# A change to a kernel

A Trainium2 kernel in raw Bass. Each change is traced through the code before it is run; then its result is given, and at the end why.

## The inputs

From the reference program:

~~~python
kernel_name = 'mk_vit_tower_postln_d1_tok_img512_r4_b3beee'
~~~

The reference program's inputs, by name, type and shape:

~~~text
x: float32 [128, 64, 64, 3]
L0_tok_conv_w: float32 [16, 16, 15, 128]
L0_tok_conv_b: float32 [128]
L0_tok_gamma: float32 [128]
L0_tok_beta: float32 [128]
L0_tok_dense_w: float32 [128, 128]
L0_tok_dense_b: float32 [128]
L0_attn_w_qkv: float32 [384, 128]
L0_attn_w_o: float32 [128, 128]
L0_ffn_Wr: float32 [128, 4]
L0_ffn_br: float32 [4]
L0_ffn_Wgate: float32 [4, 128, 4]
L0_ffn_bgate: float32 [4, 4]
L0_ffn_W1: float32 [16, 128, 512]
L0_ffn_W3: float32 [16, 128, 512]
L0_ffn_W2: float32 [16, 512, 128]
~~~

## The kernel

This version passes the check below. Parts that the changes do not touch are left out, as marked.

~~~python
from contextlib import ExitStack
import concourse.bass as bass
from concourse import mybir
ALU = mybir.AluOpType
ACT = mybir.ActivationFunctionType
AX = mybir.AxisListType
F32 = mybir.dt.float32
I32 = mybir.dt.int32
U32 = mybir.dt.uint32
P = 128
D = 128
TOKENS = 2048
QT = 512
NQ = TOKENS // QT
TPQ = QT // P
# ... lines 16 to 21 left out
G = 4
EPG = 4
E = G * EPG
GR = G + 1
HID = 512
HC = HID // P
TILES = TOKENS // P
CH = 8
RIM = 96
CAP = TOKENS + P
DUMMY = E * CAP
ROWS = DUMMY + 4 * P
META = E + 1
ROW = D + META
WEXP = 2 * HID + HC * D
# ... lines 37 to 41 left out
def build_program(nc, xmain, xrim, taps, wrim, conv_b, gamma, beta, dense_w, dense_b, wqkv_t,
                  wo_t, wroute, broute, wexp,
                  lists, sums_even, sums_odd, out):
    sums = [sums_even, sums_odd]
    ctx = ExitStack()
    with ctx:
        def sb(name, shape, dt=F32):
            return ctx.enter_context(nc.sbuf_tensor(name, shape, dt))
# ... lines 50 to 56 stand in the diff
        PT, X1T, CNT = bank[6], bank[6], bank[6]
        H0T, LG, CTXT = bank[7], bank[7], bank[7]
        ident = sb("ident", [P, P])
        wall = sb("wall", [P, E * WEXP])
        half = E // 2 * WEXP
        xcol = wall[:, half:half + 2 * CH * QT].rearrange("p (s c t) -> p s c t", s=2, c=CH)
        tapsum = wall[:, half + 2 * CH * QT:half + 2 * CH * QT + 30 * D].rearrange(
            "p (a c d) -> p a c d", a=5, c=6)
        wconv = sb("wconv", [P, CH, D])
        convb = sb("convb", [P, 1])
        gam = sb("gam", [P, 1])
        bet = sb("bet", [P, 1])
        dw = sb("dw", [P, D])
        dbcol = sb("dbcol", [P, 1])
        dbrow = sb("dbrow", [P, D])
        wqkv = sb("wqkv", [P, 3 * D])
# ... lines 73 to 80 stand in the diff
        half_ = sb("half_", [P, TILES], I32)
        newton = sb("newton", [P, TILES])
        st6b = sb("st6b", [P, TILES // 2, 6])
        mvb = sb("mvb", [P, TILES // 2, 2])
        rstdb = sb("rstdb", [P, TILES])
# ... lines 86 to 93 stand in the diff
        vT = sb("vT", [P, QT])
        kblk = sb("kblk", [P, HEADS, QT])
        vblkT = sb("vblkT", [P, HEADS, QT])
# ... lines 97 to 104 left out
        res = sb("res", [P, TPQ, D])
        rows = sb("rows", [P, TILES, ROW])
        x1 = rows[:, :, 0:D]
        x1T = sb("x1T", [P, QT])
        R = TPQ * GR
        lg = sb("lg", [P, R, 4])
        lmax = sb("lmax", [P, R])
        lsh = sb("lsh", [P, R, 4])
        lex = sb("lex", [P, R, 4])
        lsum = sb("lsum", [P, R])
# ... lines 115 to 127 stand in the diff
        mask = sb("mask", [P, R, 4])
        mp = sb("mp", [P, R, 4])
        msum = sb("msum", [P, R])
        mrec = sb("mrec", [P, R])
        wn = sb("wn", [P, R, 4])
# ... lines 133 to 139 stand in the diff
        taken = sb("taken", [P, K, TPQ])
        place = sb("place", [P, K, TPQ])
        idx = sb("idx", [P, NQ, K * TPQ], I32)
# ... lines 143 to 156 left out
        tail_row = sb("tail_row", [1, E], I32)
# ... lines 158 to 162 left out
        filler = sb("filler", [P, ROW])
# ... lines 164 to 168 left out
        warm = sb("warm", [P, 1])
# ... lines 170 to 174 left out
        ident_ok = sem("ident_ok")
        pool_c = sem("pool_c")
        wconv_ok = sem("wconv_ok")
        conv_ok = sem("conv_ok")
        yct_ok = sem("yct_ok")
        ytok_ok = sem("ytok_ok")
# ... lines 181 to 189 stand in the diff
        v_ps = sem("v_ps")
        q_ok = sem("q_ok")
        k_ok = sem("k_ok")
# ... lines 193 to 206 left out
        x1_ok = sem("x1_ok")
        x1t_ps = sem("x1t_ps")
        x1t_ok = sem("x1t_ok")
        lg_ps = sem("lg_ps")
        lsh_ok = sem("lsh_ok")
        lex_ok = sem("lex_ok")
        dve_s = sem("dve_s")
        w_in = sem("w_in")
        init_done = sem("init_done")
        filler_ok = sem("filler_ok")
        sel_ok = sem("sel_ok")
        count_ps = sem("count_ps")
        idx_ok = sem("idx_ok")
        scattered = sem("scattered")
        tcol_ok = sem("tcol_ok")
        trow_ps = sem("trow_ps")
        table_ok = sem("table_ok")
        tails = sem("tails")
# ... lines 225 to 228 left out
        added = [sem("added0"), sem("added1")]
# ... lines 230 to 246 left out
        def _(sp):
            sp.dma_start(tapsum[:, :, :, :], taps).then_inc(dma_w, 16)
            sp.dma_start(wconv[0:RIM, 6:8, :], wrim).then_inc(dma_w, 16)
            def load_x(q, slot):
# ... lines 251 to 257 stand in the diff
                sp.wait_ge(sc_ps, q)
                for h in range(HEADS):
                    sp.dma_start(kblk[DK * h:DK * (h + 1), h, :],
                                 kT[DK * h:DK * (h + 1), :]).then_inc(kblk_in, 16)
                sp.wait_ge(v_ok, q + 1)
                sp.wait_ge(vt_ps, 8 * q)
                for h in range(HEADS):
                    sp.dma_start(vblkT[DK * h:DK * (h + 1), h, :],
# ... lines 266 to 286 stand in the diff
            sp.wait_ge(scattered, 16 * K * TILES)
            def load_tile(i, s):
                at = sp.value_load(place_row[0:1, bass.ds(i, 1)], min_val=0, max_val=ROWS - P)
                sp.dma_start(xin[:, s, :], lists[bass.ds(at, P), 0:D]).then_inc(xtile_in[s], 16)
                sp.dma_start(meta[:, bass.ds(i * META, META)], lists[bass.ds(at, P), D:ROW]).then_inc(xtile_in[s], 16)
# ... lines 292 to 294 left out
            with sp.Fori(0, npairs) as j:
                for s in range(2):
                    sp.wait_ge(xt_ps, j * 2 + (s + 1))
                    load_tile(j * 2 + (s + 2), s)
            sp.wait_ge(xt_ps, npairs * 2 + 1)
            load_tile(npairs * 2 + 2, 0)
            H = TILES // 2
            for a in range(2):
                sp.wait_ge(added[a], npairs * 16 + 16)
# ... lines 304 to 307 left out
            for h in range(2):
                sp.wait_ge(fin_ok, h + 1)
                sp.wait_ge(fin_act, h + 1)
                sp.dma_start(out[:, h * H:(h + 1) * H, :], acc[:, 0, h * H:(h + 1) * H, :]).then_inc(out_done, 16)
            sp.wait_ge(out_done, 32)
        @block.gpsimd
        def _(pool):
            pool.memset(ident[:, :], 0.0).then_inc(pool_c, 1)
            pool.wait_ge(pool_c, 1)
            pool.affine_select(out=ident[:, :], in_=ident[:, :], compare_op=ALU.not_equal, fill=1.0,
                               base=0, pattern=[[-1, P]], channel_multiplier=1).then_inc(ident_ok, 1)
            pool.memset(filler[:, :], 0.0).then_inc(filler_ok, 1)
            pool.wait_ge(filler_ok, 1)
            pool.iota(filler[:, ROW - 1:ROW].bitcast(I32), pattern=[[0, 1]], base=TOKENS,
# ... lines 322 to 334 stand in the diff
                                  (steps16[:, :], [[P, TILES + 1]], 0)):
                pool.iota(dst, pattern=pat, base=0, channel_multiplier=mul,
                          allow_small_or_imprecise_dtypes=True).then_inc(ident_ok, 1)
            pool.memset(kblk[:, :, :], 0.0).then_inc(zeros, 1)
            pool.memset(vblkT[:, :, :], 0.0).then_inc(zeros, 1)
            pool.memset(qT[:, QT:QT + IMG], 0.0).then_inc(zeros, 1)
            pool.memset(pT[:, QT:QT + IMG], 0.0).then_inc(zeros, 1)
            for q in range(NQ):
                pool.wait_ge(idx_ok, q + 1)
                for k in range(K):
                    for t in range(TPQ):
                        pool.indirect_dma_start(
                            out=lists, out_offset=bass.IndirectOffsetOnAxis(
# ... lines 348 to 361 stand in the diff
                for s in range(2):
                    pool.wait_ge(yw_ok, j * 2 + (s + 2))
                    pool.wait_ge(added[s], j * 16 + 16)
                    pool.wait_ge(carried, j * 2 + (s + 1))
                    pool.tensor_tensor(waited[:, s:s + 1], mark[:, :], mark[:, :], ALU.add).then_inc(carried, 1)
                    pool.indirect_dma_start(
                        out=sums[s], out_offset=bass.IndirectOffsetOnAxis(ap=ids[:, s:s + 1].bitcast(U32), axis=0),
                        in_=yw[:, s, :], in_offset=None, bounds_check=TOKENS + P - 1,
                        compute_op=ALU.add).then_inc(added[s], 16)
        @block.scalar
        def _(ac):
# ... lines 373 to 408 stand in the diff
                ac.activation(vT[:, :].rearrange("p (m i) -> p i m", i=IPQ),
                              VB[:, :].rearrange("p (i m) -> p i m", m=IMG), ACT.Copy).then_inc(v_ok, 1)
                ac.wait_ge(q_ps, q + 1)
                ac.activation(qT[:, 0:QT], QB[:, :], ACT.Copy, scale=SCALE).then_inc(q_ok, 1)
            def values(q, fills):
                for f in fills:
                    ac.wait_ge(vt_ps, 8 * q + f + 1)
# ... lines 416 to 455 stand in the diff
            def silu_of(n, s):
                ac.wait_ge(up_ps, n + 1)
                ac.activation(act[:, s, :], bank[2 * s][:, :], ACT.Silu).then_inc(act_ok, 1)
            def gut_of(n, s):
                ac.wait_ge(gut_ps, n + 1)
# ... lines 461 to 466 stand in the diff
            gut_of(0, 0)
            with ac.Fori(0, npairs) as j:
                for s in range(2):
                    silu_of(j * 2 + (s + 2), s)
                    gut_of(j * 2 + (s + 1), 1 - s)
            for h in range(2):
                ac.wait_ge(shift_ok, h + 1)
                for t in range(h * 8 + 4, h * 8 + 8):
                    last = ac.activation(acc[:, 0, t, :], acc[:, 0, t, :], ACT.Identity, bias=shift[:, t:t + 1],
                                         scale=rstdb[:, t:t + 1])
# ... lines 477 to 483 stand in the diff
                c[0] += 1
            def settled():
                dve.wait_ge(dve_s, c[0])
# ... lines 487 to 489 left out
            step(nc.vector.tensor_tensor(tp[2], tp[2], tp[3], ALU.add))
            settled()
            step(nc.vector.tensor_tensor(wconv[:, 0:6, :], wconv[:, 0:6, :], tp[4], ALU.add))
# ... lines 493 to 499 stand in the diff
                for t in range(n):
                    step(nc.vector.bn_stats(st[:, t, :], src(t)))
# ... lines 502 to 505 left out
            def rsqrt(y, var, eps, n):
# ... lines 507 to 513 left out
                for _ in range(3):
# ... lines 515 to 518 left out
                    step(nc.vector.scalar_tensor_tensor(out=y, in0=w, scalar=1.5, in1=y, op0=ALU.add, op1=ALU.mult))
                    settled()
            def patch_norm(q):
# ... lines 522 to 536 stand in the diff
                s3 = [SC[h][:, :].rearrange("p (a m) -> p a m", m=IMG) for h in range(2)]
                for h in range(2):
                    step(nc.vector.tensor_reduce(smax[:, h * NH:(h + 1) * NH], s3[h], AX.X, ALU.max))
                settled()
                for h in range(2):
                    last = nc.vector.tensor_tensor(
                        sc[:, h * NH:(h + 1) * NH, :], s3[h],
                        smax[:, h * NH:(h + 1) * NH].unsqueeze(2).to_broadcast([P, NH, IMG]), ALU.subtract)
                last.then_inc(sh_ok, 1)
            def normalize_probs(q):
# ... lines 547 to 551 left out
                nc.vector.tensor_tensor(sc[:, :, :], sc[:, :, :],
                                        srec[:, :].unsqueeze(2).to_broadcast([P, NB * HEADS, IMG]),
# ... lines 554 to 568 stand in the diff
                lv = LG[:, 0:TPQ * GR * 4].rearrange("p (t c) -> p t c", c=GR * 4)
                step(nc.vector.tensor_tensor(lg[:, :, :].rearrange("p (t g) e -> p t (g e)", g=GR), lv,
# ... lines 571 to 574 left out
                nc.vector.tensor_tensor(lsh[:, :, :], lg[:, :, :], b4(lmax), ALU.subtract).then_inc(lsh_ok, 1)
            def router_weights(q):
# ... lines 577 to 580 left out
                settled()
                step(nc.vector.tensor_tensor(gp[:, :, :], lex[:, :, :], b4(lrec), ALU.mult))
# ... lines 583 to 608 stand in the diff
                step(nc.vector.tensor_tensor(kept[:, :, :], second[:, :, :], b4(keep2), ALU.mult))
                settled()
# ... lines 611 to 633 left out
                nc.vector.tensor_tensor(s4(sel), over_e(mk), mk[:, :, 1:GR, :], ALU.mult).then_inc(sel_ok, 1)
                for k, (a, b) in enumerate(((fi, fi), (fi, ke), (ke, fi), (ke, ke))):
                    step(nc.vector.tensor_tensor(s4(pick[:, k]), over_e(a), b[:, :, 1:GR, :], ALU.mult))
                settled()
# ... lines 638 to 652 stand in the diff
                    te(picked), te(pick),
                    pos[:, :, :].rearrange("p t e -> p (t e)").unsqueeze(1).to_broadcast([P, K, TPQ * E]), ALU.mult))
# ... lines 655 to 657 left out
                step(nc.vector.tensor_reduce(place[:, :, :], picked[:, :, :, :], AX.X, ALU.add))
                settled()
# ... lines 660 to 684 stand in the diff
                                         steps16[:, :].unsqueeze(1).to_broadcast([P, E, TILES + 1]), ALU.is_gt))
            settled()
# ... lines 687 to 702 left out
            nc.vector.scalar_tensor_tensor(out=tcol[:, 3:4], in0=tmp4[:, 1:2], scalar=float(P), in1=tmp4[:, 0:1],
                                           op0=ALU.mult, op1=ALU.add).then_inc(tcol_ok, 1)
# ... lines 705 to 711 stand in the diff
            npairs = dve.value_load(pairs[0:1, 0:1], min_val=1, max_val=40)
            def put_xt(i, s):
                dve.wait_ge(xt_ps, i + 1)
                nc.vector.tensor_copy(xT[:, s, :], bank[7][:, 0:P]).then_inc(xt_ok, 1)
            def gated(i, s):
                dve.wait_ge(act_ok, i + 1)
                nc.vector.tensor_tensor(gu[:, s, :, :].rearrange("p c t -> p (c t)"), act[:, s, :],
                                        bank[2 * s + 1][:, :], ALU.mult).then_inc(gu_ok, 1)
# ... lines 720 to 726 left out
            with dve.Fori(0, npairs) as j:
                for s in range(2):
# ... lines 729 to 736 left out
                    dve.wait_ge(added[s], j * 16 + 16)
# ... lines 738 to 740 left out
                    nc.vector.tensor_scalar(yw[:, s, :], bank[6][:, 0:D],
                                            meta[:, bass.ds((j * 2 + s) * META + e, 1)], None,
                                            ALU.mult).then_inc(yw_ok, 1)
            H = TILES // 2
            for h in range(2):
# ... lines 746 to 752 left out
                nc.vector.scalar_tensor_tensor(out=shift[:, h * H:(h + 1) * H], in0=mvb[:, :, 0], scalar=-1.0,
                                               in1=r, op0=ALU.mult, op1=ALU.mult).then_inc(shift_ok, 1)
                for t in range(H // 2):
                    i = h * H + t
                    last = nc.vector.tensor_scalar(acc[:, 0, i, :], acc[:, 0, i, :], mvb[:, t, 0:1],
                                                   rstdb[:, i:i + 1], ALU.subtract, ALU.mult)
                last.then_inc(fin_ok, 1)
        @block.tensor
# ... lines 761 to 776 stand in the diff
                for t in range(TPQ):
                    last = T.transpose(dst[:, t * P:(t + 1) * P], src(t), ident[:, :])
                return last
            tile = lambda a: (lambda t: a[:, t * P:(t + 1) * P])
            of_image = lambda a, i: a[:, :, :].rearrange("p h t -> p (h t)")[:, i:HEADS * QT:IPQ]
            held = ident[:, :].rearrange("p (c m) -> p c m", m=2 * IMG)[:, :, 0:IMG]
# ... lines 783 to 810 stand in the diff
                pe.wait_ge(v_ok, q + 1)
                pe.wait_ge(zeros, 4)
                for i in range(IPQ):
                    j, c = i // 4, i % 4
                    last = T.matmul(SC[j // 4][32 * c:32 * c + 32, (j % 4) * P:(j % 4 + 1) * P],
                                    qT[:, i * IMG:i * IMG + 32], kblk[:, :, i * IMG:(i + 1) * IMG],
                                    start=True, stop=True)
                last.then_inc(sc_ps, 1)
            def value_fills(q, fills):
                for f in fills:
                    if f == 0:
                        pe.wait_ge(vblk_in, 128 * (q + 1))
                    if f >= 2:
                        pe.wait_ge(vt_act, 8 * q + f - 1)
                    for i in range(4 * f, 4 * f + 4):
                        last = T.transpose(VT[f % 2][:, (i % 4) * D:(i % 4 + 1) * D],
                                           of_image(vblkT, i), ident[:, :])
                    last.then_inc(vt_ps, 1)
            def probs_back(q):
                pe.wait_ge(pn_ok, q + 1)
                for j in range(NB):
                    last = T.matmul(b3(PT[:, j * 64:(j + 1) * 64]),
                                    sc[:, j * HEADS:(j + 1) * HEADS, :].rearrange("p h m -> p (h m)"), held,
                                    start=True, stop=True)
                last.then_inc(pt_ps, 1)
            def context(q):
                pe.wait_ge(pt_ok, q + 1)
                pe.wait_ge(vt_act, 8 * q + 8)
                for i in range(IPQ):
                    j, c = i // 4, i % 4
                    last = T.matmul(CTX[j // 4][32 * c:32 * c + 32, (j % 4) * P:(j % 4 + 1) * P],
                                    pT[:, i * IMG:i * IMG + 32], vblk[:, i, :], start=True, stop=True)
                    if i % 16 == 15:
                        last.then_inc(ctx_ps, 1)
            def context_back(q):
                if q:
                    pe.wait_ge(lsh_ok, q)
                for j in range(NB):
                    pe.wait_ge(ctx_act, 2 * q + j // 4 + 1)
                    last = T.matmul(b3(CTXT[:, j * 64:(j + 1) * 64]), ctxs[:, j, :], held,
                                    start=True, stop=True)
# ... lines 852 to 864 stand in the diff
            def router(q):
                pe.wait_ge(x1t_ok, q + 1)
                for t in range(TPQ):
                    last = T.matmul(LG[:, t * GR * 4:(t + 1) * GR * 4], x1T[:, t * P:(t + 1) * P], wr[:, :],
                                    start=True, stop=True)
# ... lines 870 to 909 stand in the diff
            pe.wait_ge(tcol_ok, 1)
            T.matmul(CNT[0:1, 0:P], tcol[:, 2:3], ident[:, :], start=True, stop=True)
            T.matmul(CNT[0:1, P:2 * P], tcol[:, 3:4], ident[:, :], start=True, stop=True).then_inc(trow_ps, 1)
            pe.wait_ge(table_ok, 1)
            pe.wait_ge(w_in, 16 * E)
            npairs = pe.value_load(pairs[0:1, 0:1], min_val=1, max_val=40)
            def x_transpose(i, s, loads):
                pe.wait_ge(xtile_in[s], loads)
                T.transpose(bank[7][:, 0:P], xin[:, s, :], ident[:, :]).then_inc(xt_ps, 1)
# ... lines 919 to 924 left out
            def hidden_transpose(i, s):
                pe.wait_ge(gu_ok, i + 1)
                for c4 in range(HC):
                    last = T.transpose(bank[4 + s][:, c4 * P:(c4 + 1) * P], gu[:, s, c4, :], ident[:, :])
                last.then_inc(gut_ps, 1)
            def down(i, s):
# ... lines 931 to 936 left out
                last.then_inc(y_ps, 1)
# ... lines 938 to 955 left out
def host_layout(x, conv_w):
# ... lines 957 to 959 left out
    B = x.shape[0]
    S = 16
# ... lines 962 to 967 left out
    rows = np.stack([xp[:, 0:64:S, 1:65], xp[:, 17:66:S, 1:65]])
    rows = rows.reshape(2, B, 4, 4, S, 3).transpose(0, 4, 5, 1, 2, 3).reshape(RIM, NQ, QT)
# ... lines 970 to 987 left out
    wroute = np.concatenate([g["L0_ffn_Wr"], g["L0_ffn_Wgate"].transpose(1, 0, 2).reshape(D, 16)], axis=1)
# ... lines 989 to 1003 left out
    args.append(nc.dram_tensor("lists", (ROWS, ROW), F32, kind="Internal").ap())
# ... lines 1005 to 1011 left out
~~~

## The check

Each version is built for the chip and then run in the instruction-level simulator with its race detector on. The run must end, and the outputs must be finite and agree with the reference within bounds. A version can fail by a data race, a semaphore race, a deadlock, NaN or inf, wrong values, a read of memory that it has not written, or a refusal by the build. The simulator fills memory that was never written with NaN and refuses most reads of bytes that still belong to an earlier tile. The race detector takes semaphore waits and drains, with what follows from them, as order. Queue order serves between TensorE's matmuls and transposes, except in the row-tile case below; on another engine it does not order a compute instruction's write after an earlier compute instruction's read, whatever the distance. It also counts as data races, when nothing orders them, two engines on one PSUM bank and 32-partition quadrant, reads included; two matmuls from different row tiles of one tiling mode into one bank and quadrant; and two Pool instructions in which different Q7 cores both read or both write the same 16 partitions, the cores being counted from each operand's start partition. A wait on an engine's compute instruction covers its earlier compute instructions. Most reads of SBUF or PSUM bytes last written under another tensor's name are refused, padding included.

## Change 1, to the kernel above

~~~diff
--- before.py
+++ after.py
@@ -50,7 +50,8 @@
         def sem(name):
             return ctx.enter_context(nc.semaphore(name))
         bank = [ctx.enter_context(nc.psum_tensor(f"bank{i}", [P, 512], F32)) for i in range(8)]
-        CONV, NORM, QB = bank[0], bank[0], bank[0]
+        NORM, QB = bank[0], bank[0]
+        CONV = [bank[0], bank[2], bank[0], bank[0]]
         TOKM, ATT = bank[1], bank[1]
         VT, CTX = bank[2:4], bank[2:4]
         SC, KB, VB = bank[4:6], bank[4], bank[5]
@@ -73,8 +74,7 @@
         wo = sb("wo", [P, D])
         wr = sb("wr", [P, GR * 4])
         br = sb("br", [P, GR * 4])
-        tril = sb("tril", [P, 4, 4])
-        ycT = sb("ycT", [P, QT])
+        ycT = sb("ycT", [P, 2, QT])
         st6 = sb("st6", [P, TPQ, 6])
         mv = sb("mv", [P, TPQ, 2])
         rstd = sb("rstd", [P, TPQ])
@@ -86,8 +86,8 @@
         shift = sb("shift", [P, TILES])
         veps = sb("veps", [P, TILES])
         yn = sb("yn", [P, TPQ, D])
-        yT = sb("yT", [P, QT])
-        h0 = sb("h0", [P, 2, TPQ, D])
+        yT = sb("yT", [P, 2, QT])
+        pshift = sb("pshift", [P, TPQ])
         h0T = sb("h0T", [P, QT])
         qT = sb("qT", [P, QT + IMG])
         kT = sb("kT", [P, QT])
@@ -115,13 +115,11 @@
         lrec = sb("lrec", [P, R])
         gp = sb("gp", [P, R, 4])
         gt = sb("gt", [P, R, 4, 4])
-        eq = sb("eq", [P, R, 4, 4])
+        top2 = sb("top2", [P, R, 4])
         rank = sb("rank", [P, R, 4])
         first = sb("first", [P, R, 4])
         second = sb("second", [P, R, 4])
         psec = sb("psec", [P, R, 4])
-        p1 = sb("p1", [P, R])
-        p2 = sb("p2", [P, R])
         cum = sb("cum", [P, R])
         keep2 = sb("keep2", [P, R])
         kept = sb("kept", [P, R, 4])
@@ -133,7 +131,7 @@
         sel = sb("sel", [P, TPQ, E])
         before = sb("before", [P, P])
         ones = sb("ones", [P, P])
-        base = sb("base", [P, TPQ + 1, E])
+        base = sb("base", [P, NQ + 1, E])
         pos = sb("pos", [P, TPQ, E])
         pick = sb("pick", [P, K, TPQ, E])
         picked = sb("picked", [P, K, TPQ, E])
@@ -181,9 +179,11 @@
         yn_ok = sem("yn_ok")
         ynt_ok = sem("ynt_ok")
         yt_ok = sem("yt_ok")
-        h0_ps = sem("h0_ps")
         h0t_ps = sem("h0t_ps")
-        h0_ok = sem("h0_ok")
+        pstat_ok = sem("pstat_ok")
+        res_ok = sem("res_ok")
+        astat_ok = sem("astat_ok")
+        x1_dve = sem("x1_dve")
         h0t_ok = sem("h0t_ok")
         q_ps = sem("q_ps")
         k_ps = sem("k_ps")
@@ -251,7 +251,16 @@
                 sp.dma_start(xcol[:, slot, 0:6, :], xmain[q]).then_inc(x_in[slot], 16)
                 sp.dma_start(xcol[0:RIM, slot, 6:8, :], xrim[q]).then_inc(x_in[slot], 16)
             load_x(0, 0)
+            for dst, src in ((dw, dense_w), (wqkv, wqkv_t), (wo, wo_t)):
+                sp.dma_start(dst[:, :], src).then_inc(dma_c, 16)
             load_x(1, 1)
+            def load_experts(first, last):
+                for e in range(first, last):
+                    sp.dma_start(wall[:, e * WEXP:(e + 1) * WEXP], wexp[e]).then_inc(w_in, 16)
+            load_experts(0, 2)
+            for q in range(2, NQ):
+                sp.wait_ge(conv_ok, q - 1)
+                load_x(q, q % 2)
             def blocks(q):
                 sp.wait_ge(zeros, 2)
                 sp.wait_ge(k_ok, q + 1)
@@ -266,21 +275,31 @@
                                  vT[DK * h:DK * (h + 1), :]).then_inc(vblk_in, 16)
             def keep_rows(q):
                 sp.wait_ge(x1_ok, q + 1)
+                if q == NQ - 1:
+                    sp.wait_ge(x1_dve, 1)
                 sp.dma_start(sums_even[0:TOKENS, :].rearrange("(p t) d -> p t d", t=TILES)[:, q * TPQ:(q + 1) * TPQ, :],
                              rows[:, q * TPQ:(q + 1) * TPQ, 0:D]).then_inc(init_done, 16)
-            for q in range(NQ):
-                blocks(q)
-                if q + 2 < NQ:
-                    sp.wait_ge(conv_ok, q + 1)
-                    load_x(q + 2, q % 2)
-                if q:
-                    keep_rows(q - 1)
+            blocks(0)
+            load_experts(2, 6)
+            blocks(1)
+            sp.wait_ge(filler_ok, 2)
+            sp.dma_start(sums_odd.rearrange("(n p) d -> p n d", p=P),
+                         filler[:, 0:D].unsqueeze(1).to_broadcast([P, TILES + 1, D])).then_inc(init_done, 16)
+            sp.dma_start(sums_even[TOKENS:TOKENS + P, :], filler[:, 0:D]).then_inc(init_done, 16)
+            sp.dma_start(lists[DUMMY:ROWS, :].rearrange("(n p) d -> p n d", p=P),
+                         filler[:, :].unsqueeze(1).to_broadcast([P, 4, ROW])).then_inc(init_done, 16)
+            load_experts(6, 8)
             sp.wait_ge(conv_ok, NQ)
-            for e in range(E // 2, E):
-                sp.dma_start(wall[:, e * WEXP:(e + 1) * WEXP], wexp[e]).then_inc(w_in, 16)
-            keep_rows(NQ - 1)
+            load_experts(8, 11)
+            keep_rows(0)
+            blocks(2)
+            load_experts(11, E)
+            keep_rows(1)
+            blocks(3)
+            keep_rows(2)
+            keep_rows(3)
             sp.wait_ge(table_ok, 1)
-            with sp.Fori(0, E) as e:
+            with sp.Fori(0, E // 2) as e:
                 at = sp.value_load(tail_row[0:1, bass.ds(e, 1)], min_val=0, max_val=DUMMY - P)
                 sp.dma_start(lists[bass.ds(at, P), :], filler[:, :]).then_inc(tails, 16)
             sp.wait_ge(tails, 16 * E)
@@ -322,13 +341,9 @@
                       channel_multiplier=1).then_inc(filler_ok, 1)
             pool.iota(rows[:, :, ROW - 1:ROW].bitcast(I32), pattern=[[1, TILES], [0, 1]], base=0,
                       channel_multiplier=TILES).then_inc(ident_ok, 1)
-            pool.memset(tril[:, :, :], 1.0).then_inc(pool_c, 1)
-            pool.wait_ge(pool_c, 2)
-            pool.affine_select(out=tril[:, :, :], in_=tril[:, :, :], compare_op=ALU.is_gt, fill=0.0,
-                               base=0, pattern=[[1, 4], [-1, 4]], channel_multiplier=0).then_inc(ident_ok, 1)
             pool.memset(ones[:, :], 1.0).then_inc(ident_ok, 1)
             pool.memset(before[:, :], 1.0).then_inc(pool_c, 1)
-            pool.wait_ge(pool_c, 3)
+            pool.wait_ge(pool_c, 2)
             pool.affine_select(out=before[:, :], in_=before[:, :], compare_op=ALU.is_gt, fill=0.0,
                                base=0, pattern=[[1, P]], channel_multiplier=-1).then_inc(ident_ok, 1)
             for dst, pat, mul in ((tile_no[:, :], [[0, 1]], 1), (firsts[:, :], [[CAP, E]], 0),
@@ -348,14 +363,16 @@
                                 ap=idx[:, q, k * TPQ + t:k * TPQ + t + 1].bitcast(U32), axis=0),
                             in_=rows[:, q * TPQ + t, :], in_offset=None,
                             bounds_check=ROWS - 1, oob_is_err=False).then_inc(scattered, 16)
+                if q == NQ - 2:
+                    pool.wait_ge(init_done, 16 * (3 + NQ - 1))
+                    for s in range(2):
+                        pool.indirect_dma_start(
+                            out=sums[s], out_offset=bass.IndirectOffsetOnAxis(
+                                ap=filler[:, ROW - 1:ROW].bitcast(U32), axis=0),
+                            in_=filler[:, 0:D], in_offset=None, bounds_check=TOKENS + P - 1,
+                            compute_op=ALU.add).then_inc(added[s], 16)
             pool.memset(mark[:, :], 0.0).then_inc(carried, 1)
             pool.wait_ge(init_done, 16 * (3 + NQ))
-            for s in range(2):
-                pool.indirect_dma_start(
-                    out=sums[s], out_offset=bass.IndirectOffsetOnAxis(
-                        ap=filler[:, ROW - 1:ROW].bitcast(U32), axis=0),
-                    in_=filler[:, 0:D], in_offset=None, bounds_check=TOKENS + P - 1,
-                    compute_op=ALU.add).then_inc(added[s], 16)
             pool.wait_ge(table_ok, 1)
             npairs = pool.value_load(pairs[0:1, 0:1], min_val=1, max_val=40)
             with pool.Fori(0, npairs) as j:
@@ -373,36 +390,45 @@
             for dst, src in ((convb[:, :], conv_b), (gam[:, :], gamma), (bet[:, :], beta),
                              (dbcol[:, :], dense_b)):
                 ac.dma_start(dst, src.rearrange("(p a) -> p a", a=1)).then_inc(dma_c, 16)
-            for dst, src in ((dw, dense_w), (wqkv, wqkv_t), (wo, wo_t), (wr, wroute)):
-                ac.dma_start(dst[:, :], src).then_inc(dma_c, 16)
+            ac.dma_start(wr[:, :], wroute).then_inc(dma_c, 16)
             ac.dma_start(dbrow[:, :], dense_b.partition_broadcast(P)).then_inc(dma_c, 16)
             ac.dma_start(br[:, :], broute.partition_broadcast(P)).then_inc(dma_c, 16)
-            for e in range(E // 2):
-                ac.dma_start(wall[:, e * WEXP:(e + 1) * WEXP], wexp[e]).then_inc(w_in, 16)
-            ac.wait_ge(filler_ok, 2)
-            ac.dma_start(sums_odd.rearrange("(n p) d -> p n d", p=P),
-                         filler[:, 0:D].unsqueeze(1).to_broadcast([P, TILES + 1, D])).then_inc(init_done, 16)
-            ac.dma_start(sums_even[TOKENS:TOKENS + P, :], filler[:, 0:D]).then_inc(init_done, 16)
-            ac.dma_start(lists[DUMMY:ROWS, :].rearrange("(n p) d -> p n d", p=P),
-                         filler[:, :].unsqueeze(1).to_broadcast([P, 4, ROW])).then_inc(init_done, 16)
+            ac.wait_ge(ident_ok, 1)
+            ac.activation(warm[:, 0:1], ident[:, 0:1], ACT.Exp)
             ac.wait_ge(dma_c, 160)
             def conv_out(q):
                 ac.wait_ge(conv_ok, q + 1)
-                if q:
-                    ac.wait_ge(ytok_ok, q)
-                ac.activation(ycT[:, :], CONV[:, :], ACT.Identity, bias=convb[:, 0:1]).then_inc(yct_ok, 1)
+                if q > 1:
+                    ac.wait_ge(ytok_ok, q - 1)
+                ac.activation(ycT[:, q % 2, :], CONV[q][:, :], ACT.Identity, bias=convb[:, 0:1]).then_inc(yct_ok, 1)
+            def patch_normed(q):
+                ac.wait_ge(pstat_ok, q + 1)
+                for t in range(TPQ):
+                    last = ac.activation(yn[:, t, :], TOKM[:, t * P:(t + 1) * P], ACT.Identity,
+                                         bias=pshift[:, t:t + 1], scale=rstd[:, t:t + 1])
+                last.then_inc(yn_ok, 1)
+            def attention_normed(q, tiles):
+                ac.wait_ge(astat_ok, q + 1)
+                for t in tiles:
+                    last = ac.activation(x1[:, q * TPQ + t, :], res[:, t, :], ACT.Identity,
+                                         bias=shift[:, t:t + 1], scale=rstdb[:, t:t + 1])
+                last.then_inc(x1_ok, 1)
+            def x1_turned_out(q):
+                ac.wait_ge(x1t_ps, q + 1)
+                ac.activation(x1T[:, :], X1T[:, :], ACT.Copy).then_inc(x1t_ok, 1)
             def normed(q):
                 ac.wait_ge(ynt_ok, q + 1)
-                ac.activation(yT[:, :], NORM[:, :], ACT.Identity, bias=bet[:, 0:1],
+                ac.activation(yT[:, q % 2, :], NORM[:, :], ACT.Identity, bias=bet[:, 0:1],
                               scale=gam[:, 0:1]).then_inc(yt_ok, 1)
             def embedded(q):
                 ac.wait_ge(h0t_ps, q + 1)
                 ac.activation(h0T[:, :], H0T[:, :], ACT.Identity, bias=dbcol[:, 0:1]).then_inc(h0t_ok, 1)
-            def keys_values(q):
+            def keys_out(q):
                 ac.wait_ge(k_ps, q + 1)
                 if q:
                     ac.wait_ge(kblk_in, 128 * q)
                 ac.activation(kT[:, :], KB[:, :], ACT.Copy).then_inc(k_ok, 1)
+            def values_queries_out(q):
                 ac.wait_ge(v_ps, q + 1)
                 if q:
                     ac.wait_ge(vblk_in, 128 * q)
@@ -416,40 +442,47 @@
                     ac.activation(vblk[:, 4 * f:4 * f + 4, :], VT[f % 2][:, :].rearrange("p (i d) -> p i d", d=D),
                                   ACT.Copy).then_inc(vt_act, 1)
             conv_out(0)
+            patch_normed(0)
+            conv_out(1)
             normed(0)
             embedded(0)
-            keys_values(0)
-            conv_out(1)
+            keys_out(0)
+            values_queries_out(0)
+            patch_normed(1)
+            conv_out(2)
             for q in range(NQ):
-                if q:
-                    ac.wait_ge(x1t_ps, q)
-                    ac.activation(x1T[:, :], X1T[:, :], ACT.Copy).then_inc(x1t_ok, 1)
                 values(q, (0, 1))
+                if q:
+                    attention_normed(q - 1, range(TPQ))
+                    x1_turned_out(q - 1)
+                values(q, (2, 3))
                 ac.wait_ge(sh_ok, q + 1)
                 ac.activation(sc[:, :, :], sc[:, :, :], ACT.Exp).then_inc(exp_ok, 1)
+                values(q, (4, 5, 6, 7))
+                if q and q + 1 < NQ:
+                    patch_normed(q + 1)
                 if q:
                     ac.wait_ge(lsh_ok, q)
                     ac.activation(lex[:, :, :], lsh[:, :, :], ACT.Exp).then_inc(lex_ok, 1)
-                values(q, (2, 3))
                 if q + 1 < NQ:
                     normed(q + 1)
-                values(q, (4, 5, 6, 7))
-                if q + 1 < NQ:
                     embedded(q + 1)
+                if q == 0:
+                    conv_out(3)
                 ac.wait_ge(pt_ps, q + 1)
                 ac.activation(pT[:, 0:QT], PT[:, :], ACT.Copy).then_inc(pt_ok, 1)
                 if q + 1 < NQ:
-                    keys_values(q + 1)
+                    keys_out(q + 1)
                 for h in range(2):
                     ac.wait_ge(ctx_ps, 2 * q + h + 1)
                     ac.activation(ctxs[:, 4 * h:4 * h + 4, :], CTX[h][:, :].rearrange("p (j d) -> p j d", d=D),
                                   ACT.Copy).then_inc(ctx_act, 1)
+                if q + 1 < NQ:
+                    values_queries_out(q + 1)
                 ac.wait_ge(ctxt_ps, q + 1)
                 ac.activation(ctxT[:, :], CTXT[:, :], ACT.Copy).then_inc(ctx_ok, 1)
-                if q + 2 < NQ:
-                    conv_out(q + 2)
-            ac.wait_ge(x1t_ps, NQ)
-            ac.activation(x1T[:, :], X1T[:, :], ACT.Copy).then_inc(x1t_ok, 1)
+            attention_normed(NQ - 1, (2, 3))
+            x1_turned_out(NQ - 1)
             ac.wait_ge(lsh_ok, NQ)
             ac.activation(lex[:, :, :], lsh[:, :, :], ACT.Exp).then_inc(lex_ok, 1)
             ac.activation(warm[:, 0:1], convb[:, 0:1], ACT.Silu)
@@ -461,6 +494,9 @@
                 ac.activation(guT[:, s, :, :], bank[4 + s][:, :].rearrange("p (c t) -> p c t", t=P),
                               ACT.Copy).then_inc(gut_ok, 1)
             ac.wait_ge(table_ok, 1)
+            with ac.Fori(E // 2, E) as e:
+                at = ac.value_load(tail_row[0:1, bass.ds(e, 1)], min_val=0, max_val=DUMMY - P)
+                ac.dma_start(lists[bass.ds(at, P), :], filler[:, :]).then_inc(tails, 16)
             npairs = ac.value_load(pairs[0:1, 0:1], min_val=1, max_val=40)
             silu_of(0, 0)
             silu_of(1, 1)
@@ -477,7 +513,6 @@
                 last.then_inc(fin_act, 1)
         @block.vector
         def _(dve):
-            N_Q = 0
             c = [0]
             def step(inst):
                 inst.then_inc(dve_s, 1)
@@ -493,7 +528,7 @@
             settled()
             nc.vector.tensor_tensor(wconv[:, 0:6, :], wconv[:, 0:6, :], tp[2], ALU.add).then_inc(wconv_ok, 1)
             dve.wait_ge(dma_c, 160)
-            dve.wait_ge(ident_ok, 8)
+            dve.wait_ge(ident_ok, 7)
             step(nc.vector.tensor_copy(base[:, 0, :], firsts[:, :]))
             settled()
             def stats(src, st, m, n):
@@ -522,15 +557,8 @@
                 dve.wait_ge(ytok_ok, q + 1)
                 stats(lambda t: TOKM[:, t * P:(t + 1) * P], st6, mv, TPQ)
                 rsqrt(rstd[:, :], mv[:, :, 1], TOK_EPS, TPQ)
-                for t in range(TPQ):
-                    last = nc.vector.tensor_scalar(yn[:, t, :], TOKM[:, t * P:(t + 1) * P], mv[:, t, 0:1],
-                                                   rstd[:, t:t + 1], ALU.subtract, ALU.mult)
-                last.then_inc(yn_ok, 1)
-            def embed(q):
-                dve.wait_ge(h0_ps, q + 1)
-                nc.vector.tensor_tensor(h0[:, q % 2, :, :], TOKM[:, :].rearrange("p (t d) -> p t d", d=D),
-                                        dbrow[:, :].unsqueeze(1).to_broadcast([P, TPQ, D]),
-                                        ALU.add).then_inc(h0_ok, 1)
+                nc.vector.scalar_tensor_tensor(out=pshift[:, :], in0=mv[:, :, 0], scalar=-1.0, in1=rstd[:, :],
+                                               op0=ALU.mult, op1=ALU.mult).then_inc(pstat_ok, 1)
             NH = NB * HEADS // 2
             def shift_scores(q):
                 dve.wait_ge(sc_ps, q + 1)
@@ -554,15 +582,19 @@
                                         ALU.mult).then_inc(pn_ok, 1)
             def attention_norm(q):
                 dve.wait_ge(att_ps, q + 1)
-                step(nc.vector.tensor_tensor(res[:, :, :], ATT[:, :].rearrange("p (t d) -> p t d", d=D),
-                                             h0[:, q % 2, :, :], ALU.add))
-                settled()
+                nc.vector.tensor_tensor(res[:, :, :], ATT[:, :].rearrange("p (t d) -> p t d", d=D),
+                                        dbrow[:, :].unsqueeze(1).to_broadcast([P, TPQ, D]),
+                                        ALU.add).then_inc(res_ok, 1)
+                dve.wait_ge(res_ok, q + 1)
                 stats(lambda t: res[:, t, :], st6b, mvb, TPQ)
                 rsqrt(rstdb[:, 0:TPQ], mvb[:, 0:TPQ, 1], LN_EPS, TPQ)
-                for t in range(TPQ):
-                    last = nc.vector.tensor_scalar(x1[:, q * TPQ + t, :], res[:, t, :], mvb[:, t, 0:1],
-                                                   rstdb[:, t:t + 1], ALU.subtract, ALU.mult)
-                last.then_inc(x1_ok, 1)
+                nc.vector.scalar_tensor_tensor(out=shift[:, 0:TPQ], in0=mvb[:, 0:TPQ, 0], scalar=-1.0,
+                                               in1=rstdb[:, 0:TPQ], op0=ALU.mult, op1=ALU.mult).then_inc(astat_ok, 1)
+                if q == NQ - 1:
+                    for t in range(2):
+                        last = nc.vector.tensor_scalar(x1[:, q * TPQ + t, :], res[:, t, :], mvb[:, t, 0:1],
+                                                       rstdb[:, t:t + 1], ALU.subtract, ALU.mult)
+                    last.then_inc(x1_dve, 1)
             b4 = lambda a: a[:, :].unsqueeze(2).to_broadcast([P, R, 4])
             def router_logits(q):
                 dve.wait_ge(lg_ps, q + 1)
@@ -583,26 +615,21 @@
                 settled()
                 other = gp[:, :, :].unsqueeze(2).to_broadcast([P, R, 4, 4])
                 own = gp[:, :, :].unsqueeze(3).to_broadcast([P, R, 4, 4])
-                trilb = tril[:, :, :].rearrange("p i j -> p (i j)").unsqueeze(1).to_broadcast([P, R, 16])
-                f2 = lambda a: a[:, :, :, :].rearrange("p r i j -> p r (i j)")
                 step(nc.vector.tensor_tensor(gt[:, :, :, :], other, own, ALU.is_gt))
-                step(nc.vector.tensor_tensor(eq[:, :, :, :], other, own, ALU.is_equal))
-                step(nc.vector.tensor_reduce(p1[:, :], gp[:, :, :], AX.X, ALU.max))
-                settled()
-                step(nc.vector.tensor_tensor(f2(eq), f2(eq), trilb, ALU.mult))
-                settled()
-                step(nc.vector.tensor_tensor(f2(gt), f2(gt), f2(eq), ALU.add))
+                settled()
+                for i in range(1, 4):
+                    step(nc.vector.tensor_tensor(
+                        gt[:, :, i, 0:i], gp[:, :, 0:i], gp[:, :, i:i + 1].to_broadcast([P, R, i]), ALU.is_ge))
                 settled()
                 step(nc.vector.tensor_reduce(rank[:, :, :], gt[:, :, :, :], AX.X, ALU.add))
                 settled()
+                step(nc.vector.tensor_scalar(top2[:, :, :], rank[:, :, :], 2.0, None, ALU.is_lt))
                 step(nc.vector.tensor_scalar(first[:, :, :], rank[:, :, :], 0.0, None, ALU.is_equal))
                 step(nc.vector.tensor_scalar(second[:, :, :], rank[:, :, :], 1.0, None, ALU.is_equal))
                 settled()
-                step(nc.vector.tensor_tensor(psec[:, :, :], gp[:, :, :], second[:, :, :], ALU.mult))
-                settled()
-                step(nc.vector.tensor_reduce(p2[:, :], psec[:, :, :], AX.X, ALU.add))
-                settled()
-                step(nc.vector.tensor_tensor(cum[:, :], p1[:, :], p2[:, :], ALU.add))
+                step(nc.vector.tensor_tensor(psec[:, :, :], gp[:, :, :], top2[:, :, :], ALU.mult))
+                settled()
+                step(nc.vector.tensor_reduce(cum[:, :], psec[:, :, :], AX.X, ALU.add))
                 settled()
                 step(nc.vector.tensor_scalar(keep2[:, :], cum[:, :], 0.9, None, ALU.is_le))
                 settled()
@@ -638,15 +665,10 @@
                 step(nc.vector.tensor_reduce(taken[:, :, :], pick[:, :, :, :], AX.X, ALU.add))
             def list_places(q):
                 dve.wait_ge(count_ps, q + 1)
-                if q:
-                    step(nc.vector.tensor_copy(base[:, 0, :], base[:, TPQ, :]))
-                    settled()
-                for t in range(TPQ):
-                    step(nc.vector.tensor_tensor(base[:, t + 1, :], base[:, t, :],
-                                                 CNT[:, 64 + t * E:64 + (t + 1) * E], ALU.add))
-                    settled()
-                step(nc.vector.tensor_tensor(pos[:, :, :], CNT[:, 0:64].rearrange("p (t e) -> p t e", e=E),
-                                             base[:, 0:TPQ, :], ALU.add))
+                step(nc.vector.tensor_tensor(
+                    pos[:, :, :], CNT[:, 0:64].rearrange("p (t e) -> p t e", e=E),
+                    base[:, q, :].unsqueeze(1).to_broadcast([P, TPQ, E]), ALU.add))
+                step(nc.vector.tensor_tensor(base[:, q + 1, :], base[:, q, :], CNT[:, 64:80], ALU.add))
                 settled()
                 te = lambda a: a[:, :, :, :].rearrange("p k t e -> p k (t e)")
                 step(nc.vector.tensor_tensor(
@@ -660,25 +682,22 @@
                 nc.vector.tensor_tensor(idx[:, q, :].rearrange("p (k t) -> p k t", k=K), place[:, :, :],
                                         taken[:, :, :], ALU.add).then_inc(idx_ok, 1)
             patch_norm(0)
-            embed(0)
+            patch_norm(1)
             for q in range(NQ):
-                if q + 1 < NQ:
+                shift_scores(q)
+                if q and q + 1 < NQ:
                     patch_norm(q + 1)
-                shift_scores(q)
                 if q:
                     router_logits(q - 1)
                 normalize_probs(q)
                 if q:
                     router_weights(q - 1)
-                if q + 1 < NQ:
-                    embed(q + 1)
-                if q:
                     list_places(q - 1)
                 attention_norm(q)
             router_logits(NQ - 1)
             router_weights(NQ - 1)
             list_places(NQ - 1)
-            rowsn = base[:, TPQ, :]
+            rowsn = base[:, NQ, :]
             step(nc.vector.tensor_tensor(ntl[:, :], rowsn, firsts[:, :], ALU.subtract))
             settled()
             step(nc.vector.tensor_tensor(ngt[:, :, :], ntl[:, :].unsqueeze(2).to_broadcast([P, E, TILES + 1]),
@@ -705,7 +724,7 @@
             dve.wait_ge(trow_ps, 1)
             step(nc.vector.tensor_copy(expert_row[:, :], CNT[0:1, 0:P]))
             step(nc.vector.tensor_scalar(place_row[:, :], CNT[0:1, P:2 * P], float(ROWS - P), None, ALU.min))
-            step(nc.vector.tensor_copy(tail_row[:, :], base[0:1, TPQ, :]))
+            step(nc.vector.tensor_copy(tail_row[:, :], base[0:1, NQ, :]))
             step(nc.vector.tensor_copy(pairs[:, :], pairf[0:1, 0:1]))
             dve.wait_ge(dve_s, c[0])
             nc.vector.tensor_copy(tmp4[:, 2:3], tile_no[:, :]).then_inc(table_ok, 1)
@@ -761,16 +780,14 @@
         def _(pe):
             T = nc.tensor
             pe.wait_ge(wconv_ok, 1)
-            pe.wait_ge(ident_ok, 1)
-            pe.wait_ge(dma_c, 160)
             def conv(q):
                 s = q % 2
                 pe.wait_ge(x_in[s], 32 * (q // 2 + 1))
-                if q:
-                    pe.wait_ge(q_ok, q)
+                if q == 2:
+                    pe.wait_ge(q_ok, 1)
                 for ch in range(CH):
                     k = P if ch < 6 else RIM
-                    last = T.matmul(CONV[:, :], wconv[0:k, ch, :], xcol[0:k, s, ch, :],
+                    last = T.matmul(CONV[q][:, :], wconv[0:k, ch, :], xcol[0:k, s, ch, :],
                                     start=(ch == 0), stop=(ch == CH - 1))
                 last.then_inc(conv_ok, 1)
             def transposes(dst, src):
@@ -783,28 +800,27 @@
             b3 = lambda a: a.rearrange("p (c m) -> p c m", m=IMG)
             def tokens_out(q):
                 pe.wait_ge(yct_ok, q + 1)
-                if q:
-                    pe.wait_ge(h0_ok, q)
                 if q > 1:
-                    pe.wait_ge(x1_ok, q - 1)
-                transposes(TOKM, tile(ycT)).then_inc(ytok_ok, 1)
+                    pe.wait_ge(res_ok, q - 1)
+                transposes(TOKM, lambda t: ycT[:, q % 2, t * P:(t + 1) * P]).then_inc(ytok_ok, 1)
             def norm_back(q):
                 pe.wait_ge(yn_ok, q + 1)
+                if q:
+                    pe.wait_ge(yct_ok, min(q + 2, NQ))
                 transposes(NORM, lambda t: yn[:, t, :]).then_inc(ynt_ok, 1)
             def dense(q):
                 pe.wait_ge(yt_ok, q + 1)
                 if q > 1:
                     pe.wait_ge(lsh_ok, q - 1)
-                T.matmul(H0T[:, :], dw[:, :], yT[:, :], start=True, stop=True).then_inc(h0t_ps, 1)
-                for t in range(TPQ):
-                    last = T.matmul(TOKM[:, t * P:(t + 1) * P], yT[:, t * P:(t + 1) * P], dw[:, :],
-                                    start=True, stop=True)
-                last.then_inc(h0_ps, 1)
-            def keys_values_queries(q):
+                T.matmul(H0T[:, :], dw[:, :], yT[:, q % 2, :], start=True, stop=True).then_inc(h0t_ps, 1)
+            def keys(q):
                 pe.wait_ge(h0t_ok, q + 1)
-                for j, dst, done in ((1, KB, k_ps), (2, VB, v_ps), (0, QB, q_ps)):
-                    T.matmul(dst[:, :], wqkv[:, j * D:(j + 1) * D], h0T[:, :], start=True,
-                             stop=True).then_inc(done, 1)
+                T.matmul(KB[:, :], wqkv[:, D:2 * D], h0T[:, :], start=True, stop=True).then_inc(k_ps, 1)
+            def values_queries(q):
+                T.matmul(VB[:, :], wqkv[:, 2 * D:3 * D], h0T[:, :], start=True, stop=True).then_inc(v_ps, 1)
+                if q == 1:
+                    pe.wait_ge(yct_ok, NQ)
+                T.matmul(QB[:, :], wqkv[:, 0:D], h0T[:, :], start=True, stop=True).then_inc(q_ps, 1)
             def scores(q):
                 pe.wait_ge(kblk_in, 128 * (q + 1))
                 pe.wait_ge(q_ok, q + 1)
@@ -852,13 +868,17 @@
                 last.then_inc(ctxt_ps, 1)
             def attention_out(q):
                 pe.wait_ge(ctx_ok, q + 1)
-                pe.wait_ge(h0_ok, min(q + 2, NQ))
+                pe.wait_ge(yn_ok, min(q + 2, NQ))
                 for t in range(TPQ):
+                    T.matmul(ATT[:, t * P:(t + 1) * P], yT[:, q % 2, t * P:(t + 1) * P], dw[:, :],
+                             start=True, stop=False)
                     last = T.matmul(ATT[:, t * P:(t + 1) * P], ctxT[:, t * P:(t + 1) * P], wo[:, :],
-                                    start=True, stop=True)
+                                    start=False, stop=True)
                 last.then_inc(att_ps, 1)
             def x1_turned(q):
                 pe.wait_ge(x1_ok, q + 1)
+                if q == NQ - 1:
+                    pe.wait_ge(x1_dve, 1)
                 if q:
                     pe.wait_ge(idx_ok, q)
                 transposes(X1T, lambda t: x1[:, q * TPQ + t, :]).then_inc(x1t_ps, 1)
@@ -870,40 +890,51 @@
                 last.then_inc(lg_ps, 1)
             def counts(q):
                 pe.wait_ge(sel_ok, q + 1)
-                pe.wait_ge(ident_ok, 8)
+                pe.wait_ge(ident_ok, 7)
                 selv = sel[:, :, :].rearrange("p t e -> p (t e)")
-                T.matmul(CNT[:, 0:64], before[:, :], selv, start=True, stop=True)
-                T.matmul(CNT[:, 64:128], ones[:, :], selv, start=True, stop=True).then_inc(count_ps, 1)
+                T.matmul(CNT[:, 0:64], before[:, :], selv, start=True, stop=False)
+                for k in range(1, TPQ):
+                    T.matmul(CNT[:, k * E:64], ones[:, :], selv[:, 0:64 - k * E], start=False, stop=(k == TPQ - 1))
+                for t in range(TPQ):
+                    last = T.matmul(CNT[:, 64:80], ones[:, :], sel[:, t, :], start=(t == 0), stop=(t == TPQ - 1))
+                last.then_inc(count_ps, 1)
             conv(0)
+            pe.wait_ge(ident_ok, 1)
             tokens_out(0)
+            conv(1)
+            pe.wait_ge(dma_c, 160)
             norm_back(0)
+            tokens_out(1)
             dense(0)
-            keys_values_queries(0)
-            conv(1)
+            keys(0)
+            values_queries(0)
+            conv(2)
             for q in range(NQ):
+                if q and q + 1 < NQ:
+                    tokens_out(q + 1)
+                scores(q)
+                value_fills(q, (0, 1))
                 if q:
                     x1_turned(q - 1)
-                if q + 1 < NQ:
-                    tokens_out(q + 1)
+                value_fills(q, (2, 3))
                 if q:
                     router(q - 1)
-                scores(q)
-                value_fills(q, (0, 1, 2, 3))
+                value_fills(q, (4, 5, 6, 7))
                 if q + 1 < NQ:
                     norm_back(q + 1)
-                value_fills(q, (4, 5, 6, 7))
-                if q + 1 < NQ:
                     dense(q + 1)
+                if q == 0:
+                    conv(3)
                 probs_back(q)
                 if q + 1 < NQ:
-                    keys_values_queries(q + 1)
+                    keys(q + 1)
                 context(q)
+                if q + 1 < NQ:
+                    values_queries(q + 1)
+                context_back(q)
                 if q:
                     counts(q - 1)
-                context_back(q)
                 attention_out(q)
-                if q + 2 < NQ:
-                    conv(q + 2)
             x1_turned(NQ - 1)
             router(NQ - 1)
             counts(NQ - 1)
~~~

### Trace

**1. The diff, hunk by hunk.**
- CONV becomes banks 0, 2, 0, 0. `tril`, `eq`, `p1`, `p2`, `h0` go. `ycT`, `yT` get two slots. `pshift`, `top2` are new. `base` has NQ+1 rows.
- Semaphores: `h0_ps`, `h0_ok` go; `pstat_ok`, `res_ok`, `astat_ok`, `x1_dve` come.
- SP: three weight loads, experts in pieces, the three filler DMAs, `keep_rows` interleaved, half of the tails.
- Pool: tril is gone; the two priming accumulates move into q == NQ-2 behind `init_done` 16*(3+NQ-1).
- ACT: takes both normalizations, loses DMAs, issues tails 8..15.
- DVE: statistics only, shorter router ranking, shorter `list_places`.
- PE: dense folded into ATT, prefix counts accumulated in CNT, new order.

**2. Setup counts.** `dma_c`: ACT issues 4 + 3 DMAs and SP 3, so 160 holds. `ident_ok`: affine, rows iota, ones, before and three iotas give 7. `pool_c` reaches 2 before the `before` select. `w_in` covers experts 0-2, 2-6, 6-8, 8-11, 11-16, which is 16. `xcol` and `tapsum` take 8192 + 3840 = 12032 floats from `half` = 12288, so experts 0..7 never touch them, and experts 8 and up follow `conv_ok` NQ. `tails` is 8 from each queue, awaited only as the total 256.

**3. Bank 0 (NORM, QB, CONV 0, 2, 3).** PE order: conv(0), norm_back(0) after `yn_ok` 1, QB(0) after `yt_ok` 1, conv(2) after `q_ok` 1, norm_back(1) after `yct_ok` 3, conv(3) after `yt_ok` 2 in dense(1), QB(1) after `yct_ok` 4. norm_back(2) follows `q_ok` 2 from scores(1). Each overwrite has its reader's wait.

**4. Banks 2 and 3.** Is CONV[1] read before VT fills bank 2? tokens_out(1) waits `yct_ok` 2 ahead of value_fills(0), so yes. CTX(q) is released by `ctx_act` in context_back before the next fills.

**5. Bank 1 (TOKM, ATT).** tokens_out(1) follows `yn_ok` 1. attention_out(0) waits `yn_ok` 2, attention_out(1) waits 3. tokens_out(2) waits `res_ok` 1, tokens_out(3) waits 2. attention_out(3) has only `yn_ok` 4, but x1_turned(2) waited `x1_ok` 3, which follows `astat_ok` 3 and the read of ATT(2). In ATT each tile's pair is start=True, then start=False. As the Trainium skill's PSUM page has it, a later `first_mm` clears bits and not data, so finished columns survive.

**6. Bank 6 counts.** CNT[:, 0:64] gets `before`; k = 1..3 add `ones` times selv[0:64-16k] at columns 16k..64, so tile 3 gets tiles 2, 1 and 0. The group is finished before columns 64:80 start with a new clear. Those sum four tiles, and `base[q+1] = base[q] + total` matches. PT(q) was read before counts(q-1) through `pt_ok`; X1T(q) waits `idx_ok` q.

**7. Bank 7.** dense(q+1) waits `lsh_ok` q after router(q-1). context_back(q) follows `h0t_ok` in keys(q+1) and `lsh_ok` q. router(q-1) follows `ctx_ok` q. Closed.

**8. SBUF reuse.** `ycT` slot 0 is rewritten by conv_out(2) after `ytok_ok` 1. `yT` slot 0 is rewritten by normed(2) after `ynt_ok` 3, which PE signals after attention_out(0). `pshift`, `rstd` and `mv` are rewritten in patch_norm(1) after `ytok_ok` 2, issued behind `yn_ok` 1. `res`, `rstdb`, `shift` are rewritten after `att_ps` q+2, behind x1_turned(q)'s `x1_ok`. For q = 3, DVE writes tiles 0, 1 and ACT 2, 3; both semaphores are awaited by SP and PE.

**9. Router values.** `gt[i][j]` is gp[j] > gp[i], then >= for j < i, which is the former tie rule. top2 keeps ranks 0 and 1, so `cum` is p1 + p2 with exact zeros. The `settled()` between the writes orders them. Left-out lines near 609 are not judged.

**10. Deadlock.** At q = 1: ACT values(0,1), attention_normed(0), x1_turned_out(0); PE fills 0 and 1, x1_turned(0), fills 2 and 3. They mesh. DVE's shift_scores(1), patch_norm(2), router_logits(0) need tokens_out(2) and router(0), both reachable. list_places(0) needs counts(0), after context_back(1), whose inputs do not need it. SP's blocks(1) precedes keep_rows(0), blocks(2) precedes keep_rows(1). conv(3)'s load was issued before blocks(0). No cycle.

**11. `init_done`.** Increments of 16 come from three filler DMAs, then keep_rows(0), (1), (2), (3): 112 in all. The old Pool wait was for the whole 112. The new one comes in the q = 2 trip: `pool.wait_ge(init_done, 16 * (3 + NQ - 1))`, which is 96. Are the six intended DMAs the only ones able to meet it? SP issues keep_rows(3) after `x1_ok` 4 and `x1_dve` 1 only. Those come from ACT and DVE after attention_out(3). Does that chain pass through Pool's wait? DVE gives `idx_ok` 3 in list_places(2), then continues to attention_norm(3) without awaiting Pool. Nothing awaits `added` or another later Pool signal there. So keep_rows(3) may be in flight while Pool still stands at 96. SP never waits on `init_done` between its DMAs.

**12. Does queue order save it?** The Trainium skill's DMA page says completion is not FIFO per issuing engine, and that two DMAs in flight sharing one semaphore let later completions fill an earlier count. Hence 96 can consist of keep_rows(3) plus five others, or a mix of partial counts. The six DMAs before it are not proven landed. The other partial DMA waits seen, such as `x_in`, `kblk_in`, `vblk_in` and `xtile_in`, gate the next load behind the consumer; this one has no gate.

**13. Consequence.** The priming accumulates hit row TOKENS of both sums, which the filler DMAs initialise. Real corruption is improbable in time, since the fillers are much earlier, and keep_rows(3) touches rows below TOKENS. The ambiguity of the wait itself remains and exists on any schedule as a missing ordering.

**14. Weighing.** Banks, slots, counts and values close. The one open place is the intermediate wait of 96 on a semaphore whose seventh DMA is unordered with it. The forecast is a semaphore race on `init_done`; a data race on the sums would only follow from it. The doubt is whether the detector grants order to DMAs on one queue.

Verdict before the run: it fails with a semaphore race (chance of passing: 23 in 100).

### Result

The version failed with a semaphore race.

~~~text
SemaphoreRace: SP (I-180) increments semaphore 147:init_done from 96 to 112 and is not ordered after Pool (I-555)'s wait for it >= 96, which can be met by SP (I-177) (incremented it to 96) and also by this update: on hardware the wait may pass after either.
~~~

## Trying a fix

Steps 11 and 12 found this: SP (I-177) and SP (I-180) are the sixth and seventh `init_done` DMAs, and Pool (I-555) waits for 96. The seventh must be ordered after the six counted, so SP waits for 96 before `keep_rows(3)`; Pool's early priming stays.

~~~diff
--- before.py
+++ after.py
@@ -278,4 +278,5 @@
                 if q == NQ - 1:
                     sp.wait_ge(x1_dve, 1)
+                    sp.wait_ge(init_done, 16 * (3 + NQ - 1))
                 sp.dma_start(sums_even[0:TOKENS, :].rearrange("(p t) d -> p t d", t=TILES)[:, q * TPQ:(q + 1) * TPQ, :],
                              rows[:, q * TPQ:(q + 1) * TPQ, 0:D]).then_inc(init_done, 16)
~~~

Before `keep_rows(3)` only six DMAs increment `init_done`, so 96 means all of them have landed, and the increment to 112 follows every increment Pool counted. SP issued all six itself, so no deadlock arises. The priming accumulates may overlap the last row store, but they touch rows from TOKENS up, and the store stays below. The main doubt is a second fault hidden by the first, in left-out lines or in the late schedule. Chance of passing: 80 in 100.

The patched version passed the check.

The run confirms that ordering the seventh increment after the six counted ones satisfies the check; the patched version was not run on a chip. The patch cures the fault and keeps Pool's early priming. It gives up the overlap of the `keep_rows(3)` store with any of the six earlier DMAs still in flight. The cause's "must be ordered after the six counted" is too strong: ordering it after Pool's wait would also do.

## Why change 1 failed

The rule that decides the case: an increment that a wait for at least a count did not count is safe when it is ordered after that wait, or after the increments that the wait counted; here it was ordered after neither. The mechanism is on the Trainium skill's DMA page, as step 12 says. Before the change Pool waited for the full 112 before priming, so no increment was left over to meet the wait in another's place.

On a chip the wait could also pass early. The priming adds zeros to rows TOKENS to TOKENS + 127 only, and Pool later waits for all 112, so whether any output would change is unclear and not run.

The trace in hindsight. Steps 11 and 12 decided it. Step 13 is false in "hit row TOKENS of both sums": the iota with `base=TOKENS` and `channel_multiplier=1` names 128 rows, TOKENS to TOKENS + 127. Its "improbable in time" was a guess. The result settles step 14's doubt: issue order on SP's queue ordered the seventh increment neither after Pool's wait nor after the six counted increments. The patched version supplies the second of these orders. Step 1's "DVE: statistics only" is too broad: at q = 3 DVE still normalises tiles 0 and 1, as step 8 says. Step 9 set aside left-out lines of the router. No second fault was named, and the patched version showed none.

To carry over. When a DMA wait is moved earlier and lowered to a partial total, check that every later DMA on that semaphore is ordered after the waiter has passed or after the DMAs that the wait counts have landed; otherwise the wait can be met by the wrong DMA.
